# A change to a kernel

A Trainium2 kernel in raw Bass. Each change is traced through the code before it is run; then its result is given, and at the end why.

## The inputs

From the reference program:

~~~python
kernel_name = 'mk_metaformer_d2_conv_nchw768_r4_c6d681'
~~~

The reference program's inputs, by name, type and shape:

~~~text
x: float32 [8, 192, 32, 32]
L0_conv_proj_w: float32 [192, 192, 3, 3]
L0_conv_proj_b: float32 [192]
L0_conv_off_w: float32 [18, 192, 3, 3]
L0_conv_off_b: float32 [18]
L0_conv_mask_w: float32 [9, 192, 3, 3]
L0_conv_mask_b: float32 [9]
L0_conv_gamma: float32 [192]
L0_conv_beta: float32 [192]
L0_ffn_router_w: float32 [16, 192]
L0_ffn_w1: float32 [192, 3072]
L0_ffn_w2: float32 [3072, 192]
L1_conv_qkv_w: float32 [192, 192]
L1_conv_temp: float32 [12, 1]
L1_conv_out_w: float32 [192, 192]
L1_conv_out_b: float32 [192]
L1_ffn_router_w: float32 [192, 8]
L1_ffn_w_gate: float32 [8, 192, 192]
L1_ffn_w_up: float32 [8, 192, 192]
L1_ffn_w_down: float32 [8, 192, 192]
L1_ffn_ws_gate: float32 [192, 768]
L1_ffn_ws_up: float32 [192, 768]
L1_ffn_ws_down: float32 [768, 192]
L1_ffn_sg_w: float32 [192, 1]
L1_ffn_sg_b: float32 [1]
~~~

## The kernel

This version passes the check below. Parts that the changes do not touch are left out, as marked.

~~~python
from contextlib import ExitStack
import concourse.bass as bass
from concourse import mybir
import numpy as np
ALU = mybir.AluOpType
ACT = mybir.ActivationFunctionType
AX = mybir.AxisListType
F32 = mybir.dt.float32
F16 = mybir.dt.float16
I32 = mybir.dt.int32
P = 128
NIMG, H, W, C = 8, 32, 32, 192
CA, CB = 128, 64
NTOK = NIMG * H * W
T = NTOK // P
TI = T // NIMG
# ... lines 17 to 19 left out
NOM = 27
# ... lines 21 to 24 left out
E0, E1 = 16, 8
W0_WIDTHS = [128] * 8 + [256] * 8
HID0 = sum(W0_WIDTHS)
HID1R, HID1S = E1 * 192, 768
HID1 = HID1R + HID1S
# ... lines 30 to 36 left out
        self.eng, self.sem, self.n = eng, sem, 0
# ... lines 38 to 50 left out
class Kit:
    def __init__(self, nc, ctx, tag):
        self.nc, self.ctx, self.tag = nc, ctx, tag
    def sb(self, name, shape, dt=F32):
        return self.ctx.enter_context(self.nc.sbuf_tensor(f"{self.tag}_{name}", shape, dt))
    def ps(self, name, shape=(P, 512), dt=F32):
        return self.ctx.enter_context(self.nc.psum_tensor(f"{self.tag}_{name}", list(shape), dt))
    def sem(self, name):
        sem = self.nc.alloc_semaphore(f"{self.tag}_{name}")
        USED.append(sem)
        return sem
def bc(ap, n):
    return ap.unsqueeze(2).to_broadcast([ap.shape[0], ap.shape[1], n])
def at(t, n=1):
    return bass.ds(t, n)
def turn_tile(nc, ps, x, ident):
    nc.tensor.transpose(ps[:, 0:P], x[:, 0:P], ident[:])
    nc.tensor.transpose(ps[:, P:2 * P], x[:, C - P:C], ident[:])
    return nc.tensor.transpose(ps[0:CB, P:2 * P], x[:, CA:C], ident[:])
FINISH = 5
def finish_stats(dve, ch, st, mean, var, tmp, eps):
    me, qe, mo, qo = st[:, :, 1], st[:, :, 2], st[:, :, 4], st[:, :, 5]
# ... lines 73 to 77 left out
    ch.link(dve.tensor_scalar(var, var, 1.0 / C, float(eps), ALU.mult, ALU.add))
    ch.link(dve.scalar_tensor_tensor(out=var, in0=tmp, scalar=0.25, in1=var,
                                     op0=ALU.mult, op1=ALU.add))
def stage_offsets(nc, io, X, xn, st, ident, om, bias, grid, table):
    with ExitStack() as ctx:
# ... lines 83 to 85 left out
        pad_hi = k.sb("pad_hi", [P, 2, 3, HP, W], F16)
        pad_lo = k.sb("pad_lo", [P, 2, 3, HP, W], F16)
        pad_b = k.sb("pad_b", [P, 2, 3, HP, W], F16)
        wf = k.sb("wf", [P, 2, K9, NOM])
        w_a = k.sb("w_a", [P, K9, 2, NOM], F16)
        w_b = k.sb("w_b", [P, K9, 2, NOM], F16)
        omlo = k.sb("omlo", [P, 2, TI, NOM])
        zero = k.sb("zero", [FRONT, 4 * C])
        ps_t = [k.ps(f"t{i}") for i in range(RING)]
        ps_c = [k.ps(f"c{i}") for i in range(2)]
# ... lines 96 to 109 left out
        def _(sp):
            def load(g, u):
                sp.dma_start(X[:, at(g * TI, TI), :], io["x"][at(g * TI * P, TI * P)]
# ... lines 113 to 121 left out
            ow = io["om_w"].rearrange("c (k o) -> c k o", k=K9)
            sp.dma_start(wf[:, 0], ow[0:CA]).then_inc(s_w, 16)
            sp.dma_start(wf[0:CB, 1], ow[CA:C]).then_inc(s_w, 16)
            sp.dma_start(wf[CB:P, 1], ow[CA:C]).then_inc(s_w, 16)
            sp.dma_start(bias[:, 0, :], io["om_b"].to_broadcast([P, NOM])).then_inc(s_next, 16)
            sp.dma_start(grid, io["grid"]).then_inc(s_next, 16)
# ... lines 128 to 152 left out
        def _(dve):
            ch = Count(dve, s_ch)
            LINKS = FINISH + 2
            def tile_stats(g, j):
                return nc.vector.bn_stats(st[:, at(g * TI + j), :], X[:, at(g * TI + j), :])
            def variance(g, u, last):
# ... lines 159 to 161 left out
                finish_stats(nc.vector, ch, st[:, at(g * TI, TI), :], mean[:, u], rstd[:, u], tmp[:, u], 1e-6)
# ... lines 163 to 167 left out
            def low(t, u, j):
# ... lines 169 to 171 left out
                b = ps_t[j % RING][CB:P, P:2 * P].rearrange("p (r x) -> p r x", x=W)
                nc.vector.tensor_tensor(pad_lo[:, u, 1, rows], a, pad_hi[:, u, 1, rows], ALU.subtract)
                pb = pad_b[CB:P, u, 1, rows]
                nc.vector.tensor_tensor(pb, b, pb, ALU.subtract).then_inc(s_lo, 1)
            def image(g, u, nth, following=True):
                reciprocal(g, u)
                dve.wait_ge(s_tab[u], 1 + 4 * 16 * nth)
                for j in range(TI):
                    t = g * TI + j
                    nc.vector.tensor_scalar(xn[:, u * TI + j, :], X[:, at(t), :], mean[:, u, j:j + 1], rstd[:, u, j:j + 1],
# ... lines 182 to 191 left out
                for pad in (pad_lo, pad_b):
                    for kx, dst, src in SHIFTS:
                        last = nc.vector.tensor_copy(pad[:, u, kx, 1:1 + H, dst], pad[:, u, 1, 1:1 + H, src])
                last.then_inc(s_shift, 1)
            def gather_conv(g, u):
                dve.wait_ge(s_cl, g + 1)
                src = ps_c[u][:, 0:TI * 2 * NOM].rearrange("p (t s o) -> p t s o", s=2, o=NOM)[:, :, 0, :]
                nc.vector.tensor_tensor(om[:, at(g * TI, TI), :], src, omlo[:, u], ALU.add).then_inc(s_cfree, 1)
# ... lines 200 to 207 left out
            ch.link(nc.vector.memset(w_b[CB:P, :, 1, :], 0.0))
            nc.vector.tensor_tensor(w_a[:, :, 1, :], wf[:, 0], w_a[:, :, 0, :], ALU.subtract)
            nc.vector.tensor_tensor(w_b[0:CB, :, 1, :], wf[0:CB, 1], w_b[0:CB, :, 0, :], ALU.subtract).then_inc(s_wsplit, 1)
# ... lines 211 to 220 left out
        def _(act):
# ... lines 222 to 226 left out
            def image(g, u, following=True):
# ... lines 228 to 238 left out
                for kx, dst, src in SHIFTS:
                    last = nc.scalar.activation(pad_hi[:, u, kx, 1:1 + H, dst], pad_hi[:, u, 1, 1:1 + H, src], ACT.Copy)
                last.then_inc(s_shift_hi, 1)
            def conv_low(g, u):
                act.wait_ge(s_conv, 2 + g + 1)
                act.wait_ge(s_cfree, g + 1)
                src = ps_c[u][:, 0:TI * 2 * NOM].rearrange("p (t s o) -> p t s o", s=2, o=NOM)[:, :, 1, :]
                nc.scalar.activation(omlo[:, u], src, ACT.Copy).then_inc(s_cl, 1)
# ... lines 247 to 256 left out
        def _(pe):
# ... lines 258 to 263 left out
            def image(g, u):
                for j in range(TI):
# ... lines 266 to 268 left out
                    turn_tile(nc, ps_t[j % RING], xn[:, u * TI + j, :], ident).then_inc(s_tp, 1)
            def conv(g, u):
# ... lines 271 to 273 left out
                for j in range(TI):
                    o = j * 2 * NOM
                    for tap in range(K9):
                        ky, kx = tap // 3, tap % 3
                        first = j == 0 and tap == 0
                        for n, (pad, wt, cols) in enumerate(((pad_hi, w_a, 2), (pad_b, w_b, 2), (pad_lo, w_a, 1))):
                            last = nc.tensor.matmul(ps_c[u][:, o:o + cols * NOM], pad[:, u, kx].rearrange("p y x -> p (y x)")
                                                    [:, (j * ROWS + ky) * W:(j * ROWS + ky) * W + P],
                                                    wt[:, tap, 0:cols, :], start=(first and n == 0),
# ... lines 283 to 293 left out
class Corners:
# ... lines 295 to 310 left out
    def rows_and_weights(self, dve, ch, part):
        v = self.nc.vector
        t0, t1 = self.PARTS[part]
        cols = slice(t0 * K9, t1 * K9)
        f = {n: a[:, cols] for n, a in self.flat.items()}
        fl, om, grid = self.fl[:, cols], self.om[:, t0:t1, :], self.grid[:, :, cols]
# ... lines 317 to 347 left out
def stage_deform(nc, io, om, bias, grid, scratch, table, Y, ones, ident, sums):
    with ExitStack() as ctx:
# ... lines 350 to 361 left out
        ps_t = [k.ps(f"t{i}") for i in range(4)]
        ps_y = [k.ps(f"y{i}") for i in range(2)]
        ps_s = k.ps("s")
# ... lines 365 to 376 left out
        def _(sp):
            full = (CONV_M - 1) * P
            sp.dma_start(wconv[:, 0:CONV_M - 1, :], io["conv_w"][0:full].rearrange("(m p) c -> p m c", p=P)).then_inc(s_w, 16)
            sp.dma_start(wconv[0:CONV_K - full, CONV_M - 1, :], io["conv_w"][full:CONV_K]).then_inc(s_w, 16)
# ... lines 381 to 489 left out
        def _(pe):
# ... lines 491 to 496 left out
            def turn(t, u, banks):
                for q in banks:
# ... lines 499 to 501 left out
                    for j, m in enumerate(blocks[q]):
                        last = nc.tensor.transpose(ps_t[q][0:rows(m), j * P:(j + 1) * P],
                                                   samp[:, u, m * P:m * P + rows(m)], ident[:])
# ... lines 505 to 534 left out
            add_sums(T - 2, 0)
            add_sums(T - 1, 1)
            pe.wait_ge(s_sum, 2 + T)
            pe.sem_inc(s_sums, 1)
def stage_batchnorm(nc, io, X, Y, sums, st):
    with ExitStack() as ctx:
        k = Kit(nc, ctx, "bn")
        par = k.sb("par", [P, 3, C])
        mean, var, scale, shift = (k.sb(n, [P, 1, C]) for n in ("mean", "var", "scale", "shift"))
        s_in, s_ch, s_var, s_sd = k.sem("loaded"), k.sem("dve_chain"), k.sem("variance_ready"), k.sem("std_ready")
        s_mul, s_z, s_gelu, s_add = k.sem("scaled"), k.sem("normalised"), k.sem("gelu_done"), k.sem("added")
        s_aff = k.sem("scale_shift_ready")
        block = ctx.enter_context(nc.Block())
        GRP = 8
        @block.sync
        def _(sp):
            for n, name in enumerate(("gamma", "beta", "conv_b")):
                sp.dma_start(par[:, n, :], io[name].to_broadcast([P, C])).then_inc(s_in, 16)
        @block.vector
        def _(dve):
            v, ch = nc.vector, Count(dve, s_ch)
            m, q, sc, sh = mean[:, 0], var[:, 0], scale[:, 0], shift[:, 0]
            dve.wait_ge(s_in, 48)
            ch.link(v.tensor_scalar(m, sums[:, 0:C], 1.0 / NTOK, None, ALU.mult))
            ch.link(v.tensor_scalar(q, sums[:, C:2 * C], 1.0 / NTOK, None, ALU.mult))
            ch.link(v.tensor_tensor(sc, m, m, ALU.mult))
            ch.link(v.tensor_tensor(q, q, sc, ALU.subtract))
            ch.link(v.tensor_scalar(q, q, 0.0, 1e-5, ALU.max, ALU.add))
            dve.sem_inc(s_var, 1)
            ch.link(v.tensor_tensor(sh, m, par[:, 2], ALU.add))
            ch.link(v.tensor_tensor(sh, par[:, 2], sh, ALU.subtract))
            dve.wait_ge(s_sd, 1)
            ch.link(v.reciprocal(q, q))
            ch.link(v.tensor_tensor(sc, q, par[:, 0], ALU.mult))
            ch.link(v.tensor_tensor(sh, sh, sc, ALU.mult))
            ch.link(v.tensor_tensor(sh, sh, par[:, 1], ALU.add))
            dve.sem_inc(s_aff, 1)
            def scaled(g):
                y = Y[:, at(g * GRP, GRP), :]
                v.tensor_tensor(y, y, scale[:].to_broadcast([P, GRP, C]), ALU.mult).then_inc(s_mul, 1)
            def add_back(g):
                dve.wait_ge(s_gelu, g + 1)
                x = X[:, at(g * GRP, GRP), :]
                v.tensor_tensor(x, x, Y[:, at(g * GRP, GRP), :], ALU.add).then_inc(s_add, 1)
            def stats(g):
                dve.wait_ge(s_add, g + 1)
                for j in range(GRP):
                    v.bn_stats(st[:, at(g * GRP + j), :], X[:, at(g * GRP + j), :])
            G = T // GRP
            scaled(0)
            scaled(1)
            with dve.Fori(2, G) as g:
                scaled(g)
                add_back(g - 2)
                stats(g - 2)
            for g in (G - 2, G - 1):
                add_back(g)
                stats(g)
        @block.gpsimd
        def _(pool):
            pool.wait_ge(s_aff, 1)
            with pool.Fori(0, T // GRP) as g:
                pool.wait_ge(s_mul, g + 1)
                y = Y[:, at(g * GRP, GRP), :]
                nc.gpsimd.tensor_tensor(y, y, shift[:].to_broadcast([P, GRP, C]), ALU.add).then_inc(s_z, 1)
        @block.scalar
        def _(act):
            act.wait_ge(s_var, 1)
            nc.scalar.activation(var[:, 0], var[:, 0], ACT.Sqrt).then_inc(s_sd, 1)
            with act.Fori(0, T // GRP) as g:
                act.wait_ge(s_z, g + 1)
                y = Y[:, at(g * GRP, GRP), :]
                nc.scalar.activation(y, y, ACT.Gelu).then_inc(s_gelu, 1)
PIECE = 768
def split_parts(srcs, hi, lo):
    for c in range(0, hi.shape[1], PIECE):
        d = min(c + PIECE, hi.shape[1])
# ... lines 612 to 618 stand in the diff
        m = min(n + step, src.shape[0] // P)
        yield ([(src[n * P:m * P].rearrange("(n p) c -> p n c", p=P), 0)],
               hi[:, n:m].rearrange("p n c -> p (n c)"), lo[:, n:m].rearrange("p n c -> p (n c)"))
class Splitter:
    NB = 2
    def __init__(self, k, parts):
        self.nc, self.parts = k.nc, parts
        self.buf = k.sb("piece", [P, self.NB, PIECE])
        self.s_in = [k.sem(f"piece_loaded{i}") for i in range(self.NB)]
        self.s_hi, self.s_done = k.sem("piece_hi"), k.sem("piece_split")
    def load(self, sp):
        for n, (srcs, hi, lo) in enumerate(self.parts):
            if n >= self.NB:
                sp.wait_ge(self.s_done, n - self.NB + 1)
            for src, p0 in srcs:
                rows = src.shape[0]
                dst = self.buf[p0:p0 + rows, n % self.NB, 0:hi.shape[1]]
                if len(src.shape) == 3:
                    dst = dst.rearrange("p (n c) -> p n c", c=C)
                sp.dma_start(dst, src).then_inc(self.s_in[n % self.NB], 16)
    def split(self, pool):
        v, loads = self.nc.gpsimd, [0] * self.NB
        for n, (srcs, hi, lo) in enumerate(self.parts):
            r = n % self.NB
            loads[r] += len(srcs)
            pool.wait_ge(self.s_in[r], 16 * loads[r])
            w = hi.shape[1]
            v.tensor_copy(hi, self.buf[0:hi.shape[0], r, 0:w]).then_inc(self.s_hi, 1)
# ... lines 647 to 653 stand in the diff
        NR = router.shape[1]
        mean, rstd, tmp = k.sb("mean", [P, T]), k.sb("rstd", [P, T]), k.sb("tmp", [P, T])
        xd = k.sb("xd", [P, RING, C])
        RSCALE = 64.0
        rf = k.sb("rf", [P, 2, NR])
        rs = k.sb("rs", [P, 2, 2, NR], F16)
        prob = k.sb("prob", [P, T, LG])
        rest = k.sb("rest", [P, T, LG])
        top = k.sb("top", [P, T, 8])
        red = k.sb("red", [P, T])
        sgb = k.sb("sgb", [P, 1])
        comb = rest
        combt = k.sb("combt", [LG, NTOK])
        NC = nexp + (shared_bias is not None)
        weights = Splitter(k, parts)
        ps_t = [k.ps(f"t{i}") for i in range(RING)]
        ps_l = k.ps("logits", [P, T * 2 * LG])
        s_w, s_ch = k.sem("router_loaded"), k.sem("dve_chain")
        s_var, s_sd, s_xd = k.sem("variance_ready"), k.sem("std_ready"), k.sem("tile_normalised")
        s_tp, s_hi, s_lo, s_log = k.sem("transposed"), k.sem("hi_ready"), k.sem("lo_ready"), k.sem("logits_ready")
# ... lines 674 to 679 stand in the diff
            sp.dma_start(rf[:, 0], router[0:CA]).then_inc(s_w, 16)
            sp.dma_start(rf[0:CB, 1], router[CA:C]).then_inc(s_w, 16)
            sp.dma_start(rf[CB:P, 1], router[CA:C]).then_inc(s_w, 16)
            if shared_bias is not None:
                sp.dma_start(sgb[:], shared_bias.to_broadcast([P, 1])).then_inc(s_sgb, 16)
            weights.load(sp)
            sp.wait_ge(s_cc, 1 + T // RING)
            sp.dma_start(comb_t[0:NC], combt[0:NC, :]).then_inc(s_st, 16)
# ... lines 688 to 693 stand in the diff
            v, ch = nc.vector, Count(dve, s_ch)
            finish_stats(v, ch, st, mean[:], rstd[:], tmp[:], eps)
            dve.sem_inc(s_var, 1)
            dve.wait_ge(s_sd, 1)
            ch.link(v.reciprocal(rstd[:], rstd[:]))
            dve.wait_ge(s_w, 48)
            ch.link(v.tensor_scalar(rf[:], rf[:], RSCALE, None, ALU.mult))
            ch.link(v.tensor_copy(rs[:, :, 0], rf[:]))
            ch.link(v.tensor_tensor(rs[:, :, 1], rf[:], rs[:, :, 0], ALU.subtract))
            dve.sem_inc(s_rs, 1)
            def normalise(t, r):
                m, s = mean[:, at(t)], rstd[:, at(t)]
                v.tensor_scalar(xd[:, r, :], X[:, at(t), :], m, s, ALU.subtract, ALU.mult).then_inc(s_xd, 1)
            def low(t, r):
                dve.wait_ge(s_hi, t + 1)
                cols = at(t * P, P)
                v.tensor_tensor(xl[:, cols], ps_t[r][:, 0:P], xh[:, cols], ALU.subtract)
                v.tensor_tensor(xb[CB:P, cols], ps_t[r][CB:P, P:2 * P], xb[CB:P, cols], ALU.subtract).then_inc(s_lo, 1)
            SKEW = 3
            for t in range(RING):
                normalise(t, t)
                if t >= SKEW:
                    low(t - SKEW, t - SKEW)
            with dve.Fori(1, T // RING) as q:
                for r in range(RING):
                    normalise(RING * q + r, r)
                    low(RING * q + r - SKEW, (r - SKEW) % RING)
            for t in range(T - SKEW, T):
                low(t, t % RING)
            lg = ps_l[:].rearrange("p (t c) -> p t c", c=2 * LG)
            dve.wait_ge(s_part, 1)
            ch.link(v.scalar_tensor_tensor(out=prob[:, :, 0:NR], in0=lg[:, :, 0:NR], scalar=1 / RSCALE,
                                           in1=rest[:, :, 0:NR], op0=ALU.mult, op1=ALU.add))
            ch.link(v.tensor_reduce(red[:], prob[:, :, 0:nexp], AX.X, ALU.max))
            ch.link(v.tensor_tensor(prob[:, :, 0:nexp], prob[:, :, 0:nexp], bc(red[:], nexp), ALU.subtract))
            if shared_bias is not None:
                dve.wait_ge(s_sgb, 16)
                ch.link(v.tensor_scalar(prob[:, :, nexp], prob[:, :, nexp], sgb[:, 0:1], -1.0, ALU.add, ALU.mult))
            dve.sem_inc(s_sub, 1)
            dve.wait_ge(s_exp, 1)
            if topk < 8:
                for j in range(8 - topk):
                    last = v.memset(prob[:, :, nexp + 1 + j:nexp + 2 + j], -2.0 - j)
                ch.link(last)
            width = nexp if topk == 8 else nexp + 1 + 8 - topk
            for t in range(T):
                last = v.max(top[:, t, :], prob[:, t, 0:nexp])
            ch.link(last)
            if topk < 8:
                for j in range(8 - topk):
                    last = v.memset(top[:, :, topk + j:topk + j + 1], -2.0 - j)
                ch.link(last)
            for t in range(T):
                last = v.match_replace(rest[:, t, 0:width], top[:, t, :], prob[:, t, 0:width], -1.0)
            ch.link(last)
            ch.link(v.scalar_tensor_tensor(out=comb[:, :, 0:nexp], in0=rest[:, :, 0:nexp], scalar=0.0,
                                           in1=prob[:, :, 0:nexp], op0=ALU.is_lt, op1=ALU.mult))
            ch.link(v.tensor_reduce(red[:], comb[:, :, 0:nexp], AX.X, ALU.add))
            ch.link(v.reciprocal(red[:], red[:]))
            if shared_bias is not None:
                ch.link(v.tensor_scalar(tmp[:], prob[:, :, nexp], 1.0, None, ALU.add))
                ch.link(v.reciprocal(tmp[:], tmp[:]))
                ch.link(v.tensor_copy(comb[:, :, nexp], tmp[:]))
                ch.link(v.tensor_scalar(tmp[:], tmp[:], -1.0, 1.0, ALU.mult, ALU.add))
                ch.link(v.tensor_tensor(red[:], red[:], tmp[:], ALU.mult))
            ch.link(v.tensor_tensor(comb[:, :, 0:nexp], comb[:, :, 0:nexp], bc(red[:], nexp), ALU.mult))
            dve.sem_inc(s_comb, 1)
        @block.scalar
        def _(act):
            act.wait_ge(s_var, 1)
            nc.scalar.activation(rstd[:], rstd[:], ACT.Sqrt).then_inc(s_sd, 1)
            with act.Fori(0, T // RING) as q:
                for r in range(RING):
                    t = RING * q + r
                    cols = at(t * P, P)
                    act.wait_ge(s_tp, t + 1)
                    nc.scalar.activation(xh[:, cols], ps_t[r][:, 0:P], ACT.Copy)
                    nc.scalar.activation(xb[:, cols], ps_t[r][:, P:2 * P], ACT.Copy).then_inc(s_hi, 1)
# ... lines 772 to 775 left out
            width = nexp + (shared_bias is not None)
# ... lines 777 to 782 left out
        def _(pe):
            pe.sem_inc(s_lo, RING)
            def turn(t, r):
                pe.wait_ge(s_xd, t + 1)
                pe.wait_ge(s_lo, t + 1)
                turn_tile(nc, ps_t[r], xd[:, r, :], ident).then_inc(s_tp, 1)
            def logits(t):
# ... lines 790 to 792 left out
                nc.tensor.matmul(out, xh[:, at(t * P, P)], ra, start=True, stop=False)
                nc.tensor.matmul(out, xl[:, at(t * P, P)], ra, start=False, stop=False)
                nc.tensor.matmul(out, xb[:, at(t * P, P)], rb, start=False, stop=True).then_inc(s_log, 1)
            for t in range(RING):
                turn(t, t)
            pe.wait_ge(s_rs, 1)
            with pe.Fori(1, T // RING) as q:
                for r in range(RING):
                    turn(RING * q + r, r)
                    logits(RING * q + r - RING)
            for t in range(T - RING, T):
                logits(t)
            pe.sem_inc(s_cc, 1)
            pe.wait_ge(s_comb, 1)
            for q in range(T // RING):
                if q >= RING:
                    pe.wait_ge(s_cc, 1 + q - RING + 1)
                for j in range(RING):
                    last = nc.tensor.transpose(ps_t[q % RING][0:NC, j * P:(j + 1) * P], comb[:, q * RING + j, 0:NC], ident[:])
                last.then_inc(s_ct, 1)
def stage_ffn(nc, tag, X, xh, xl, xb, comb_t, up, gate, down, loads, func, st=None, out=None):
    with ExitStack() as ctx:
        k = Kit(nc, ctx, tag)
        NH, NL = down[0].shape[1], len(loads)
        SKEW, HB = (2, 3) if gate else (3, 4)
        assert NH % HB == 0 and HB > SKEW
        hf = k.sb("hf", [P, HB, CHUNK])
        hg = k.sb("hg", [P, 2, CHUNK]) if gate else None
        hc = k.sb("hc", [P, 2, CHUNK]) if gate else None
        hh = k.sb("hh", [P, HB, CHUNK], F16)
        hl = k.sb("hl", [P, HB, CHUNK], F16)
        acc = k.sb("acc", [P, TC, C]) if out is not None else None
        coef = k.sb("coef", [P, NL, CHUNK])
        NPS = 2 if gate else 4
        ps_u = [k.ps(f"up{i}") for i in range(NPS)]
        ps_g = [k.ps(f"gate{i}") for i in range(NPS)] if gate else None
        ps_o = [k.ps(f"out{j}") for j in range(TC)]
        CG = 4
        s_coef = [k.sem(f"coefs_loaded{q}") for q in range(-(-NL // CG))]
        s_up, s_gate = k.sem("up_ready"), k.sem("gate_ready")
        s_act, s_mul, s_hf = k.sem("activated"), k.sem("up_scaled"), k.sem("hidden_ready")
        s_hh, s_hl, s_used = k.sem("hi_ready"), k.sem("lo_ready"), k.sem("hidden_used")
        s_acc, s_out = k.sem("accumulated"), k.sem("stored")
        block = ctx.enter_context(nc.Block())
        load_of = {blk: n for n, (_, blks) in enumerate(loads) for blk in blks}
        group_dmas = [sum(len(rows) for rows, _ in loads[q * CG:(q + 1) * CG]) for q in range(len(s_coef))]
        last_block = [loads[min((q + 1) * CG, NL) - 1][1][-1] for q in range(len(s_coef))]
        @block.sync
        def _(sp):
            sp.sem_inc(s_hf, HB)
            def load(i, q):
                tok = i % NCHUNK * CHUNK
                for n in range(q * CG, min((q + 1) * CG, NL)):
                    for e, r0, r1 in loads[n][0]:
                        sp.dma_start(coef[r0:r1, n, :], comb_t[e:e + 1, at(tok, CHUNK)].to_broadcast([r1 - r0, CHUNK]))\
                          .then_inc(s_coef[q], 16)
            for q in range(len(s_coef)):
                load(0, q)
            with sp.Fori(0, NCHUNK) as i:
                for q in range(len(s_coef)):
                    sp.wait_ge(s_hf, HB + i * NH + last_block[q] + 1)
                    load(i + 1, q)
                if out is not None:
                    sp.wait_ge(s_acc, (i + 2) * TC)
                    sp.dma_start(out[at(i * CHUNK, CHUNK)].rearrange("(t p) c -> p t c", p=P), acc[:]).then_inc(s_out, 16)
            if out is not None:
                sp.wait_ge(s_out, 1 + 16 * NCHUNK)
            for q in range(len(s_coef)):
                sp.wait_ge(s_coef[q], 16 * group_dmas[q] * (NCHUNK + 1))
        @block.tensor
        def _(pe):
            pe.sem_inc(s_hl, 1)
            pe.sem_inc(s_acc, TC)
            if out is not None:
                pe.sem_inc(s_out, 1)
            def product(ps, w, n, cols):
                wa_h, wa_l, wbb, wbl = w
                c = slice(n * P, (n + 1) * P)
                nc.tensor.matmul(ps[:], wa_h[:, c], xh[:, cols], start=True, stop=False)
# ... lines 872 to 878 stand in the diff
                if not prologue or m >= NPS:
                    pe.wait_ge(s_hf, HB - NPS + i * NH + m + 1)
                if gate:
                    product(ps_g[n % NPS], gate, n, cols).then_inc(s_gate, 1)
                product(ps_u[n % NPS], up, n, cols).then_inc(s_up, 1)
            def expert(i, n):
                pe.wait_ge(s_hl, 1 + i * NH + n + 1)
                s = n % HB
                for j in range(TC):
                    tok = slice(j * P, (j + 1) * P)
                    if n == 0:
                        pe.wait_ge(s_acc, i * TC + j + 1)
                    for m, (a, b) in enumerate(((hh, down[0]), (hh, down[1]), (hl, down[0]))):
                        last = nc.tensor.matmul(ps_o[j][:, 0:C], a[:, s, tok], b[:, n, :],
                                                start=(n == 0 and m == 0), stop=(n == NH - 1 and m == 2))
                last.then_inc(s_used, 1)
            for m in range(SKEW):
                hidden(0, m, True)
            with pe.Fori(0, NCHUNK) as i:
                for n in range(NH):
                    hidden(i, n + SKEW)
                    expert(i, n)
        @block.scalar
        def _(act):
            act.sem_inc(s_used, HB)
            def activate(b, n):
                if gate:
                    act.wait_ge(s_gate, b + 1)
                    act.wait_ge(s_hf, HB - 2 + b + 1)
                    nc.scalar.activation(hg[:, n % 2], ps_g[n % NPS][:], func).then_inc(s_act, 1)
                else:
                    act.wait_ge(s_up, b + 1)
                    act.wait_ge(s_used, b + 1)
                    nc.scalar.activation(hf[:, n % HB], ps_u[n % NPS][:], func).then_inc(s_act, 1)
            def high(b, n):
                act.wait_ge(s_hf, HB + b + 1)
                act.wait_ge(s_used, b + 1)
                nc.scalar.activation(hh[:, n % HB], hf[:, n % HB], ACT.Copy).then_inc(s_hh, 1)
            activate(0, 0)
            with act.Fori(0, NCHUNK) as i:
                for n in range(NH):
                    activate(i * NH + n + 1, (n + 1) % NH)
                    high(i * NH + n, n)
            for m in range(SKEW - 1):
                activate(NCHUNK * NH + m + 1, m + 1)
                high(NCHUNK * NH + m, m)
        @block.vector
        def _(dve):
            v = nc.vector
            def scale(i, m):
                n, b = m % NH, i * NH + m
                q = load_of[n] // CG
                if n == 0 or load_of[n - 1] // CG != q:
                    dve.wait_ge(s_coef[q], 16 * group_dmas[q] * (i + 1 + m // NH))
                c = coef[:, load_of[n], :]
                if gate:
                    dve.wait_ge(s_up, b + 1)
                    v.tensor_tensor(hc[:, n % 2], c, ps_u[n % NPS][:], ALU.mult).then_inc(s_mul, 1)
                    dve.wait_ge(s_act, b + 1)
                    dve.wait_ge(s_mul, b + 1)
                    dve.wait_ge(s_used, b + 1)
                    v.tensor_tensor(hf[:, n % HB], hg[:, n % 2], hc[:, n % 2], ALU.mult).then_inc(s_hf, 1)
                else:
                    dve.wait_ge(s_act, b + 1)
                    v.tensor_tensor(hf[:, n % HB], hf[:, n % HB], c, ALU.mult).then_inc(s_hf, 1)
            def low(b, n):
                dve.wait_ge(s_hh, b + 1)
                v.tensor_tensor(hl[:, n % HB], hf[:, n % HB], hh[:, n % HB], ALU.subtract).then_inc(s_hl, 1)
            scale(0, 0)
            for m in range(1, SKEW):
                scale(0, m)
                low(m - 1, m - 1)
            with dve.Fori(0, NCHUNK) as i:
                for n in range(NH):
                    m = n + SKEW
                    scale(i, m)
                    low(i * NH + m - 1, (m - 1) % NH)
                dve.wait_ge(s_used, HB + (i + 1) * NH)
                for j in range(TC):
                    x = X[:, at(i * TC + j), :]
# ... lines 959 to 962 left out
                if st is not None:
                    dve.wait_ge(s_acc, TC + (i + 1) * TC)
                    for j in range(TC):
                        v.bn_stats(st[:, at(i * TC + j), :], X[:, at(i * TC + j), :])
            dve.wait_ge(s_hl, 1 + NCHUNK * NH + SKEW - 1)
def stage_attention(nc, io, X, st, ident):
    with ExitStack() as ctx:
        k = Kit(nc, ctx, "att")
        RING, HALF = 4, CHUNK
# ... lines 972 to 990 left out
        ps_t = [k.ps("ta"), k.ps("tb")]
        ps_q = [[k.ps(f"q{h}{b}") for b in "ab"] for h in range(2)]
        ps_s, ps_o = k.ps("s"), k.ps("o")
        out_pair = (ps_o[:, 0:2 * C], ps_s[:, P:P + 2 * C])
        ROWSB = (P, CB)
        c0 = (0, CA)
# ... lines 997 to 1012 left out
        def _(sp):
            for name, dst in (("qkv", wq), ("out_w", wo), ("headmask", hm)):
                for b in range(2):
                    sp.dma_start(dst[0:ROWSB[b], b, :], io[name][c0[b]:c0[b] + ROWSB[b]]).then_inc(s_in, 16)
            sp.dma_start(temp[:, 0, :], io["temp"].to_broadcast([P, HEADS])).then_inc(s_in, 16)
            sp.dma_start(wos[CB:CB + 1, 1, :], io["out_b"]).then_inc(s_in, 16)
        @block.vector
        def _(dve):
            v, c = nc.vector, Count(dve, s_ch0)
            finish_stats(v, c, st, mean[:], rstd[:], tmp[:], 1e-6)
# ... lines 1023 to 1026 left out
            def norm(g):
                for j in range(TI):
# ... lines 1029 to 1031 left out
                    v.tensor_scalar(xd[:, j], X[:, at(t), :], mean[:, at(t)], rstd[:, at(t)],
# ... lines 1033 to 1041 left out
            def softmax(g, ch):
# ... lines 1043 to 1045 left out
                ch.link(v.tensor_reduce(red[:], z[:], AX.X, ALU.max))
# ... lines 1047 to 1049 left out
                ch.link(v.tensor_reduce(red[:], z[:], AX.X, ALU.add))
# ... lines 1051 to 1055 left out
            def values(g, u, ch):
                dve.wait_ge(s_o, 1 + 4 * g)
                for h in range(2):
                    dve.wait_ge(s_sum, 1 + 2 * g + h + 1)
                    cols = slice(h * HALF, (h + 1) * HALF)
                    for b in range(2):
                        r = slice(0, ROWSB[b])
                        v.tensor_tensor(val[r, b, cols], w[r, u, b, cols], pib[r, h, b], ALU.mult)
                        last = v.scalar_tensor_tensor(out=scr[r, b], in0=w2[r, u, b, cols], scalar=1.0, in1=pib[r, h, b],
# ... lines 1065 to 1080 left out
            def add(g):
                for r in range(TI // 2):
                    dve.wait_ge(s_o, 1 + 4 * g + r + 1)
                    x = X[:, at(g * TI + 2 * r, 2), :]
                    v.tensor_tensor(x, out_pair[r % 2].rearrange("p (t c) -> p t c", c=C), x, ALU.add).then_inc(s_add, 1)
            norm(0)
            for t_ in (dot[:], psum_pi[:], ssq[:], hm[CB:P, 1]):
                last = v.memset(t_, 0.0)
            c.link(v.memset(val[CB:CB + 1, 1], 1.0))
            dve.sem_inc(s_sum, 1)
            def stats(g):
                dve.wait_ge(s_add, 2 + 4 * g + 4)
                for j in range(TI):
                    t = (g + NIMG) % NIMG * TI + j
                    v.bn_stats(st[:, at(t), :], X[:, at(t), :])
# ... lines 1096 to 1113 left out
        def _(act):
# ... lines 1115 to 1125 left out
            def keep_w(g, u):
                act.wait_ge(s_fold, g + 1)
                for h in range(2):
                    act.wait_ge(s_q, 1 + 2 * g + h + 1)
                    cols = slice(h * HALF, (h + 1) * HALF)
                    for b in range(2):
                        r = slice(0, ROWSB[b])
                        nc.scalar.activation(w[r, u, b, cols], ps_q[h][b][r, :], ACT.Copy)
                        last = nc.scalar.activation(w2[r, u, b, cols], ps_q[h][b][r, :], ACT.Square,
# ... lines 1135 to 1160 left out
        def _(pe):
# ... lines 1162 to 1164 left out
            def turn(g, h):
                pe.wait_ge(s_xt, 1 + 2 * g + h)
                for j in range(RING):
                    pe.wait_ge(s_xd, g * TI + h * RING + j + 1)
                    for b in range(2):
                        last = nc.tensor.transpose(ps_t[b][0:ROWSB[b], j * P:(j + 1) * P],
                                                   xd[:, h * RING + j, c0[b]:c0[b] + ROWSB[b]], ident[:])
                last.then_inc(s_turn, 1)
            def project(g):
                if isinstance(g, int) and g == 0:
                    pe.wait_ge(s_in, 128)
                for h in range(2):
# ... lines 1177 to 1181 left out
                    cols = slice(h * HALF, (h + 1) * HALF)
                    for b in range(2):
                        oc = slice(c0[b], c0[b] + ROWSB[b])
                        nc.tensor.matmul(ps_q[h][b][0:ROWSB[b], :], wq[:, 0, oc], xt[:, 0, cols], start=True, stop=False)
                        last = nc.tensor.matmul(ps_q[h][b][0:ROWSB[b], :], wq[0:CB, 1, oc], xt[0:CB, 1, cols],
                                                start=False, stop=True)
                    last.then_inc(s_q, 1)
            def head_sums(g, u):
                pe.wait_ge(s_r, g + 1)
                pe.wait_ge(s_sub, 1 + g)
                if not isinstance(g, int) or g > 1:
                    pe.wait_ge(s_add, 2 + 4 * (g - 2) + 4)
                for j in range(TI):
                    o = ps_s[:, j * HEADS:(j + 1) * HEADS]
                    tok = slice(j * P, (j + 1) * P)
                    nc.tensor.matmul(o, w2[:, u, 0, tok], rm[:, 0], start=True, stop=False)
                    last = nc.tensor.matmul(o, w2[0:CB, u, 1, tok], rm[0:CB, 1], start=False, stop=True)
                last.then_inc(s_s, 1)
            def turn_pi(g):
                pe.wait_ge(s_pe, g + 1)
                for h in range(2):
                    if isinstance(g, int) and g == NIMG - 1:
                        pe.wait_ge(s_sum, 1 + 2 * g + h - 1)
                    else:
                        pe.wait_ge(s_w, 1 + 2 * g + h + 3)
                    for j in range(RING):
                        for b in range(2):
                            last = nc.tensor.transpose(ps_q[h][b][0:ROWSB[b], j * P:(j + 1) * P],
                                                       pe_[:, h * RING + j, c0[b]:c0[b] + ROWSB[b]], ident[:])
                    last.then_inc(s_p, 1)
            def out_project(g):
                pe.wait_ge(s_fold, 2 + g + 1)
                for r in range(TI // 2):
                    pe.wait_ge(s_add, 4 * g + r + 1)
                    if r == 1 and not (isinstance(g, int) and g == NIMG - 1):
                        pe.wait_ge(s_sub, 1 + g + 2)
                    for j in range(2):
                        o = out_pair[r % 2][:, j * C:(j + 1) * C]
                        tok = slice((2 * r + j) * P, (2 * r + j + 1) * P)
                        nc.tensor.matmul(o, val[:, 0, tok], wos[:, 0], start=True, stop=False)
                        last = nc.tensor.matmul(o, val[0:CB + 1, 1, tok], wos[0:CB + 1, 1], start=False, stop=True)
                    last.then_inc(s_o, 1)
            def step(g, u, now=False, before=False, last=False):
                if last:
                    turn_pi(g - 2)
                if now:
                    turn(g, 0)
                if before:
                    head_sums(g - 1, 1 - u)
                if now:
                    turn(g, 1)
                    project(g)
                if last:
                    out_project(g - 2)
            images(pe, step)
def program(nc, io, out):
    table = nc.dram_tensor("corner_table", (NTOK + FRONT, 4 * C), F32, kind="Internal").ap()
    USED.clear()
    with ExitStack() as ctx:
        k = Kit(nc, ctx, "all")
        X = k.sb("x", [P, T, C])
        Y = k.sb("y", [P, T, C])
        sums = k.sb("sums", [P, 2 * C])
        st = k.sb("st", [P, T, 6])
        ident, ones = k.sb("ident", [P, P]), k.sb("ones", [P, P])
        setup_constants(nc, ident, ones)
        with ExitStack() as early:
            ke = Kit(nc, early, "early")
            bias = ke.sb("bias", [P, 1, NOM])
            xn, free = Y[:, 0:2 * TI, :], Y[:, 2 * TI:, :].rearrange("p t c -> p (t c)")
            n_om, n_grid = T * NOM, 3 * T * K9
            om = free[:, 0:n_om].rearrange("p (t o) -> p t o", o=NOM)
            grid = free[:, n_om:n_om + n_grid].rearrange("p (d n) -> p d n", d=3)
            scratch = free[:, n_om + n_grid:n_om + n_grid + Corners.SCRATCH]
            stage_offsets(nc, io, X, xn, st, ident, om, bias, grid, table)
            stage_deform(nc, io, om, bias, grid, scratch, table, Y, ones, ident, sums)
        stage_batchnorm(nc, io, X, Y, sums, st)
        turned = Y[:].rearrange("p t c -> p (t c)").bitcast(F16).rearrange("p (a n) -> p a n", a=3)
        xh, xl, xb = turned[:, 0], turned[:, 1], turned[:, 2]
# ... lines 1261 to 1270 stand in the diff
                blk += w // P
            stage_ffn(nc, "ffn0", X, xh, xl, xb, comb_t, up, None, down, loads, ACT.Gelu_apprx_tanh, st)
        clear_semaphores(nc)
# ... lines 1274 to 1280 stand in the diff
            for w, routed, shared in ((gate, "wg", "wsg"), (up, "wu", "wsu")):
                parts += split_up(io[routed], *(a[:, 0:HID1R] for a in w))
                parts += split_up(io[shared], *(a[:, HID1R:HID1] for a in w))
            nr = HID1R // P
# ... lines 1285 to 1291 stand in the diff
                loads += [([(e, 0, P)], [b]), ([(e, 0, CB), (e + 1, CB, P)], [b + 1]), ([(e + 1, 0, P)], [b + 2])]
            loads.append(([(E1, 0, P)], list(range(nr, HID1 // P))))
            stage_ffn(nc, "ffn1", X, xh, xl, xb, comb_t, up, gate, down, loads, ACT.Silu, out=out)
def setup_constants(nc, ident, ones):
    with ExitStack() as ctx:
        k = Kit(nc, ctx, "const")
        s = k.sem("set")
        block = ctx.enter_context(nc.Block())
        @block.gpsimd
        def _(pool):
            nc.gpsimd.memset(ident[:], 0.0).then_inc(s, 1)
            nc.gpsimd.memset(ones[:], 1.0)
            pool.wait_ge(s, 1)
            nc.gpsimd.affine_select(out=ident[:], in_=ident[:], compare_op=ALU.not_equal, fill=1.0, base=0,
                                    pattern=[[-1, P]], channel_multiplier=1).then_inc(s, 1)
            pool.wait_ge(s, 2)
def layouts(i):
    f = np.ascontiguousarray
    ar = {k: np.asarray(v) for k, v in i.items()}
    om_w = np.concatenate([ar["L0_conv_off_w"], ar["L0_conv_mask_w"]], 0).reshape(NOM, C, K9).transpose(1, 2, 0)
    p, t, k = np.meshgrid(np.arange(P), np.arange(T), np.arange(K9), indexing="ij")
    grid = np.stack([(t % TI) * ROWS + p // W - 1 + k // 3, p % W - 1 + k % 3,
                     (t // TI) * H * W + FRONT], 1).astype(np.float32)
    return {
        "x": f(ar["x"].reshape(NIMG, C, H * W).transpose(0, 2, 1).reshape(NTOK, C)),
        "om_w": f(om_w.reshape(C, K9 * NOM)),
        "om_b": f(np.concatenate([ar["L0_conv_off_b"], ar["L0_conv_mask_b"]]).reshape(1, NOM)),
        "grid": f(grid.reshape(P, 3, T * K9)),
        "conv_w": f(ar["L0_conv_proj_w"].reshape(C, C, K9).transpose(2, 1, 0).reshape(CONV_K, C)),
        "conv_b": f(ar["L0_conv_proj_b"].reshape(1, C)),
        "gamma": f(ar["L0_conv_gamma"].reshape(1, C)),
        "beta": f(ar["L0_conv_beta"].reshape(1, C)),
        "router0": f(ar["L0_ffn_router_w"].T),
        "w1_0": f(ar["L0_ffn_w1"]),
        "w2_0": f(ar["L0_ffn_w2"]),
        "qkv": f(ar["L1_conv_qkv_w"].T),
        "temp": f(ar["L1_conv_temp"].reshape(1, HEADS)),
        "out_w": f(ar["L1_conv_out_w"].T),
        "out_b": f(ar["L1_conv_out_b"].reshape(1, C)),
        "headmask": f((np.arange(C)[:, None] // DH == np.arange(HEADS)).astype(np.float32)),
        "router1": f(np.concatenate([ar["L1_ffn_router_w"], ar["L1_ffn_sg_w"]], 1)),
        "sg_b": f(ar["L1_ffn_sg_b"].reshape(1, 1)),
        "wg": f(ar["L1_ffn_w_gate"].transpose(1, 0, 2).reshape(C, HID1R)),
        "wu": f(ar["L1_ffn_w_up"].transpose(1, 0, 2).reshape(C, HID1R)),
        "wd": f(ar["L1_ffn_w_down"].reshape(HID1R, C)),
        "wsg": f(ar["L1_ffn_ws_gate"]),
        "wsu": f(ar["L1_ffn_ws_up"]),
        "wsd": f(ar["L1_ffn_ws_down"]),
    }
def kernel(**inputs):
    import concourse.bacc as bacc
    from concourse.bass_utils import run_bass_kernel_spmd
    nc = bacc.Bacc("TRN2", target_bir_lowering=False, num_devices=1)
    arrays = {f"in_{n}": a for n, a in layouts(inputs).items()}
    io = {n[3:]: nc.dram_tensor(n, a.shape, mybir.dt.from_np(a.dtype), kind="ExternalInput").ap()
          for n, a in arrays.items()}
    out = nc.dram_tensor("out", (NTOK, C), F32, kind="ExternalOutput").ap()
    program(nc, io, out)
    got = run_bass_kernel_spmd(nc, [arrays], core_ids=[0]).results[0]["out"]
    return np.ascontiguousarray(got.reshape(NIMG, H * W, C).transpose(0, 2, 1)).reshape(NIMG, C, H, W)
~~~

## The check

Each version is built for the chip and then run in the instruction-level simulator with its race detector on. The run must end, and the outputs must be finite and agree with the reference within bounds. A version can fail by a data race, a semaphore race, a deadlock, NaN or inf, wrong values, a read of memory that it has not written, or a refusal by the build. The simulator fills memory that was never written with NaN and refuses most reads of bytes that still belong to an earlier tile.

## Change 1, to the kernel above

~~~diff
--- before.py
+++ after.py
@@ -612,7 +612,7 @@
         yield [(src[:, c:d], p0) for src, p0 in srcs], hi[:, c:d], lo[:, c:d]
 def split_up(src, wa_h, wa_l, wbb, wbl):
     yield from split_parts([(src[0:CA], 0)], wa_h, wa_l)
-    yield from split_parts([(src[CA:C], 0), (src[CA:C], CB)], wbb, wbl)
+    yield from split_parts([(src[CA:C], 0), (src[CA:C], CB)], wbb, wbl[0:CB])
 def split_down(src, hi, lo):
     step = PIECE // C
     for n in range(0, src.shape[0] // P, step):
@@ -647,7 +647,7 @@
             pool.wait_ge(self.s_hi, n + 1)
             rows = lo.shape[0]
             v.tensor_tensor(lo, self.buf[0:rows, r, 0:w], hi[0:rows], ALU.subtract).then_inc(self.s_done, 1)
-def stage_route(nc, io, tag, X, st, xh, xl, xb, comb_t, ident, eps, router, nexp, topk, parts, shared_bias=None):
+def stage_route(nc, io, tag, X, st, xh, xl, xb, comb_t, ident, eps, router, nexp, topk, parts, halves, shared_bias=None):
     with ExitStack() as ctx:
         k = Kit(nc, ctx, tag)
         RING = 4
@@ -674,6 +674,7 @@
         s_comb, s_ct, s_cc, s_st = k.sem("comb_ready"), k.sem("comb_turned"), k.sem("comb_copied"), k.sem("comb_stored")
         s_rs, s_part = k.sem("router_split"), k.sem("lo_logits_copied")
         s_sub, s_exp, s_sgb = k.sem("logits_shifted"), k.sem("exp_done"), k.sem("bias_loaded")
+        s_half = k.sem("halves_cleared")
         block = ctx.enter_context(nc.Block())
         @block.sync
         def _(sp):
@@ -688,6 +689,9 @@
             sp.wait_ge(s_st, 16)
         @block.gpsimd
         def _(pool):
+            for half in halves:
+                nc.gpsimd.memset(half, 0.0).then_inc(s_half, 1)
+            pool.wait_ge(s_half, len(halves))
             weights.split(pool)
         @block.vector
         def _(dve):
@@ -872,7 +876,7 @@
                 nc.tensor.matmul(ps[:], wa_h[:, c], xl[:, cols], start=False, stop=False)
                 nc.tensor.matmul(ps[:], wa_l[:, c], xh[:, cols], start=False, stop=False)
                 nc.tensor.matmul(ps[:], wbb[:, c], xb[:, cols], start=False, stop=False)
-                return nc.tensor.matmul(ps[:], wbl[0:CB, c], xb[0:CB, cols], start=False, stop=True)
+                return nc.tensor.matmul(ps[:], wbl[:, c], xb[:, cols], start=False, stop=True)
             def hidden(i, m, prologue=False):
                 n = m % NH
                 cols = at((i + 1) % NCHUNK * CHUNK if m >= NH else i * CHUNK, CHUNK)
@@ -1261,10 +1265,11 @@
         comb_t = nc.dram_tensor("comb_by_expert", (LG, NTOK), F32, kind="Internal").ap()
         with ExitStack() as ffn:
             kf = Kit(nc, ffn, "w0")
-            up = [kf.sb(n, [P, HID0], F16) for n in ("ah", "al", "bb")] + [kf.sb("bl", [CB, HID0], F16)]
+            up = [kf.sb(n, [P, HID0], F16) for n in ("ah", "al", "bb")] + [kf.sb("bl", [P, HID0], F16)]
             down = [kf.sb(n, [P, HID0 // P, C], F16) for n in ("dh", "dl")]
             parts = list(split_up(io["w1_0"], *up)) + list(split_down(io["w2_0"], *down))
-            stage_route(nc, io, "route0", X, st, xh, xl, xb, comb_t, ident, 1e-5, io["router0"], E0, 8, parts)
+            stage_route(nc, io, "route0", X, st, xh, xl, xb, comb_t, ident, 1e-5, io["router0"], E0, 8, parts,
+                        [up[3][CB:P, :]])
             loads, blk = [], 0
             for e, w in enumerate(W0_WIDTHS):
                 loads.append(([(e, 0, P)], [blk + j for j in range(w // P)]))
@@ -1274,7 +1279,7 @@
         stage_attention(nc, io, X, st, ident)
         with ExitStack() as ffn:
             kf = Kit(nc, ffn, "w1")
-            gate, up = ([kf.sb(f"{g}{n}", [P, HID1], F16) for n in ("ah", "al", "bb")] + [kf.sb(f"{g}bl", [CB, HID1], F16)]
+            gate, up = ([kf.sb(f"{g}{n}", [P, HID1], F16) for n in ("ah", "al", "bb")] + [kf.sb(f"{g}bl", [P, HID1], F16)]
                         for g in ("g", "u"))
             down = [kf.sb(n, [P, HID1 // P, C], F16) for n in ("dh", "dl")]
             parts = []
@@ -1285,7 +1290,7 @@
             parts += split_down(io["wd"], *(a[:, 0:nr] for a in down))
             parts += split_down(io["wsd"], *(a[:, nr:HID1 // P] for a in down))
             stage_route(nc, io, "route1", X, st, xh, xl, xb, comb_t, ident, 1e-5, io["router1"], E1, 2, parts,
-                        io["sg_b"])
+                        [gate[3][CB:P, :], up[3][CB:P, :]], io["sg_b"])
             loads = []
             for e in range(0, E1, 2):
                 b = e // 2 * 3
~~~

### Trace

1. The diff, hunk by hunk.
   - `split_up`: the low target of the second weight pair becomes `wbl[0:CB]`.
   - `stage_route` signature: new positional parameter `halves`, placed before `shared_bias`.
   - New semaphore `s_half`, named "halves_cleared".
   - Pool block: one `memset(half, 0.0)` per entry, each incrementing `s_half`, then `pool.wait_ge(s_half, len(halves))`.
   - `product`: the last matmul takes `wbl[:, c]` and `xb[:, cols]` in place of the 0:CB rows. It touches the banks of `ps_u` and `ps_g`.
   - `program`: `bl`, `gbl` and `ubl` grow from [64, n] to [128, n] F16. Both `stage_route` calls pass the upper halves.

2. Shapes through `split_up`. For w0, `up` holds four tensors with HID0 = 8·128 + 8·256 = 3072 columns. `wbl[0:CB]` is [64, 3072], and `yield [...], hi[:, c:d], lo[:, c:d]` gives hi [128, 768] and lo [64, 768] for c = 0, 768, 1536, 2304. For w1, `a[:, 0:HID1R]` gives [128, 1536], so `wbl[0:CB]` is [64, 1536], in two pieces; the shared part [128, 768] makes one. Does indexing with a single slice fail on a tensor? Partial indexing of a tensor is used in `wf[0:CB, 1]` and `wf[:, 0]`, and single-slice views in `hi[0:rows]`. The shapes close.

3. The Pool subtraction. `rows = lo.shape[0]` must stay 64. If it had become 128, the low residue would also be written to the upper half and the product would gain w_lo·x_lo. With `wbl[0:CB]`, rows = 64, and `v.tensor_tensor(lo, self.buf[0:rows, r, 0:w], hi[0:rows], ALU.subtract)` writes partitions 0..63 only. The list `srcs` still has two DMAs, so `loads[r] += len(srcs)` and the wait at 16·loads[r] are unchanged.

4. Who writes partitions 64..127 of the low tile before the matmul reads them? In w0, `[up[3][CB:P, :]]` is [64, 3072], all columns. In w1, `[gate[3][CB:P, :], up[3][CB:P, :]]` covers 2304 columns of each tile. Index 3 is the low tile, since the list order is ah, al, bb, bl. Partitions 0..63 get w0 columns 0..3071 from four pieces, and w1 columns 0..1535 and 1536..2303 from the routed and shared parts. Every byte read has a writer, so no unwritten read remains.

5. Values of the added rows. The moving operand is now all of `xb`. `turn_tile` puts channels 128..191 on partitions 0..63 through `x[:, CA:C]`. Channels 64..191 are first placed on 0..127, leaving 128..191 on partitions 64..127. ACT copies all of that to `xb`, and DVE replaces `xb[CB:P]` by its residue. The new sum is w_lo·x_hi over rows 0..63 plus 0·x_lo over rows 64..127. Could a NaN in `xb[CB:P]` turn 0·NaN into NaN? Those rows are already read by the matmul just above, `wbb[:, c], xb[:, cols]`. They are written for every tile: `low` runs for t = 0 from the prologue (t = 3 calls low(0, 0)), continues in the loop with RING·q + r − 3, and ends with T−3..T−1. T = 8192/128 = 64, so 64 tiles are covered, and the residues are finite. The added term is exactly zero.

6. Accumulation flags and geometry. The last matmul keeps `start=False, stop=True` on `ps[:]`, the same 512-column bank. Its contraction is now 128 rows, F16 on both sides, both starting at partition 0. The output starts at partition 0 with 128 columns of stationary data, as in the matmuls before it. The group still opens with one `start=True`, so its bits are handled as before. `hidden` attaches the increment to the returned instruction, and that is still the last matmul.

7. Is SBUF space exceeded? Doubling the partitions adds no columns: w0 bl takes 3072·2 = 6144 bytes per partition both ways, and each w1 low tile 2304·2 = 4608. The allocator reserves a tile's bytes on all 128 partitions even when its shape has fewer. Per-partition use therefore does not grow, and no other tile was living in the upper half.

8. The memset on Pool. Its target is SBUF, F16, starting at partition 64 with 64 partitions, at an even address, with a fill of 0.0. The Trainium skill lists memset among this engine's operations and bars it only from PSUM. No operand rule is broken.

9. `s_half` by hand. route0: one memset, value 1, wait for 1. route1: two memsets, value 2, wait for 2. Can a different increment satisfy the wait? Both come from Pool, nothing else names `s_half`, and the awaited number is the full count. The tags "route0" and "route1" give separate semaphores, and each enters `USED` through `Kit.sem`. The names start from zero. The body of `clear_semaphores` is left out, but route1's semaphore is created after that call in the program order.

10. Is the semaphore budget at risk? The printed stages use 9 in batchnorm, 18 + 4 per route and 4 + 10 per ffn. Two routes and two ffns come to 72, and 81 with batchnorm. The other stages' lists are partly left out, so no total can be formed; the growth is two.

11. Memory order. Neighbours on Pool: the memset comes before `weights.split(pool)`, whose first instruction is a wait on `s_in[0]` and then a copy to `wa_h`, a different tile. The skill's GPSIMD page warns that consecutive Pool instructions are no barrier between the Q7 cores. Here `pool.wait_ge(s_half, len(halves))` stands between, and the later `lo` writes use partitions 0..63 while the clear uses 64..127, so they share no bytes. In route1 the two memsets target two different tiles and need no order between them.

12. Memory order across stages. Before the clear, those bytes may have belonged to tiles of batchnorm or attention. Attention's tail is left out. The DMAs and Pool writes of `piece` and the other weight tiles start at that same place, after the same block end. The clear runs inside the route block on its own engine. The only reader of the upper half is PE in the `stage_ffn` block, and Pool has by then waited for full completion of every memset. The read is therefore ordered by a completed semaphore plus the block boundary.

13. Deadlock? SP `load` fills pieces 0 and 1, then waits for `s_done`. Pool reaches split after the memsets, which wait for nothing. No other engine waits for `s_half`. The delay breaks no wait, so no cycle arises.

14. Arguments. The first call ends `E0, 8, parts, [up[3][CB:P, :]]` and leaves `shared_bias` None. The second ends `parts, [gate..., up...], io["sg_b"]`. The positions match `parts, halves, shared_bias`, and NC and the router columns stay as they were.

15. Weighing. The riskiest new access is PE's read of `wbl[CB:P, c]`. It is closed by `nc.gpsimd.memset(half, 0.0).then_inc(s_half, 1)` over full width together with `pool.wait_ge(s_half, len(halves))`, and its value is closed by the finite residues in `xb`. No fault was found; the forecast is that the version passes with unchanged results.

Verdict before the run: it passes the check (chance of passing: 95 in 100).

### Result

The version passed the check. It also gave the right result on a Trainium2 chip.

## Why change 1 passed

A near version failed with a data race:

~~~text
RaceCondition: Serialization hazard (Pool instruction with Q7 core 0 writing SBUF partitions 64-79 then Pool instruction with Q7 core 4 writing SBUF partitions 64-79): the earlier instruction is Pool instruction #670 and engine Pool is only synchronized with Pool instructions through #669 when the current instruction issues; two Q7 cores both reading, or both writing, the same 16 SBUF partitions at the same time can corrupt data and hang the Pool engine (seen on trn2 hardware). Make the Pool engine wait for the earlier instruction's completion before it issues the current one.
Earlier instruction:
[cut]
~~~

From that version to this one:

~~~diff
--- before.py
+++ after.py
@@ -675,4 +675,5 @@
         s_rs, s_part = k.sem("router_split"), k.sem("lo_logits_copied")
         s_sub, s_exp, s_sgb = k.sem("logits_shifted"), k.sem("exp_done"), k.sem("bias_loaded")
+        s_half = k.sem("halves_cleared")
         block = ctx.enter_context(nc.Block())
         @block.sync
@@ -690,5 +691,6 @@
         def _(pool):
             for half in halves:
-                nc.gpsimd.memset(half, 0.0)
+                nc.gpsimd.memset(half, 0.0).then_inc(s_half, 1)
+            pool.wait_ge(s_half, len(halves))
             weights.split(pool)
         @block.vector
~~~

The place most easily broken is the new clear at the head of the Pool block. `[up[3][CB:P, :]]` starts at partition 64, and a Pool compute instruction counts its Q7 cores from the operand's start partition. So core 0 clears partitions 64-79 and core 3 clears 112-127. The first piece's `v.tensor_copy(hi, ...)` writes 128 rows from partition 0, so its core 4 writes 64-79. The tiles differ, but two cores write the same 16 partitions, and program order does not hold one core back for another.

`.then_inc(s_half, 1)` on each memset and `pool.wait_ge(s_half, len(halves))` make Pool wait for completion before the copy. The near version had a bare `nc.gpsimd.memset(half, 0.0)`, and its message names this pattern: core 0, then core 4, both writing 64-79, with Pool synchronized only through #669 when #670 mattered. The pair is likely the last memset and the first copy; the message gives no code line. The wait for `s_in[0]` covers the load, not the memset. The rule comes from the message; the GPSIMD page adds that consecutive Pool instructions are no barrier.

The values hold too: the memset fills rows 64 to 127 of the low tiles with zero, and `xb` is finite there.

The trace in hindsight. The forecast was right. Step 11 decided it by finding the wait between the memsets and `weights.split(pool)`, but it weighed bytes and tiles, not which core serves a partition. Its words "the later `lo` writes use partitions 0..63" are false: only those to `wbl[0:CB]` do, while `wa_l` and the `down` low tiles take 128 rows. Its "target two different tiles and need no order" has a true conclusion, but the reason is only half given: the tiles share no bytes, and both memsets start at 64, so each core keeps the same partitions; different tiles alone did not protect the near version. The recounted semaphores, 72 and 81, hold. Step 12 rests partly on attention's left-out tail and step 9 on the left-out body of `clear_semaphores`; the passing runs showed no fault there.

To carry over. When a Pool instruction is added whose operand starts at another partition than its Pool neighbour's, map each core to its 16 partitions from each start, and look for a completion wait between them even if the tiles differ.
